# Attention part: completion tracking of the four per-unit stores to DRAM, and the waits that rest on it

A Trainium2 kernel in raw Bass, reviewed for correctness before it was run.

## The reference

~~~python
import numpy as np
import jax
import jax.numpy as jnp
def _softmax(x, axis=-1):
    return jax.nn.softmax(x, axis=axis)
def _gelu(x):
    return jax.nn.gelu(x, approximate=True)
def _silu(x):
    return jax.nn.silu(x)
def _sigmoid(x):
    return jax.nn.sigmoid(x)
def _layernorm(x, axis=-1, eps=1e-05):
    m = jnp.mean(x, axis=axis, keepdims=True)
    v = jnp.var(x, axis=axis, keepdims=True)
    return (x - m) / jnp.sqrt(v + eps)
def _scatter_add(tgt, idx, src, axis=0):
    return tgt.at[idx].add(src)
def _segment_sum(src, seg, n):
    return jax.ops.segment_sum(src, seg, n)
kernel_name = 'mk_macaron_d1_jaxref_r8_432e40'
def setup_inputs(seed: int=0):
    np.random.seed(seed)
    _w = jnp.asarray
    def _L0_attn_setup():
        import jax, jax.numpy as jnp
        import numpy as np
        B, S = (2, 128)
        HIDDEN = 256
        NUM_K, NUM_V = (16, 32)
        DK, DV = (128, 128)
        KCONV = 4
        EPS = 1e-06
        KEY_DIM = NUM_K * DK
        VAL_DIM = NUM_V * DV
        RATIO = NUM_V // NUM_K
        def _l2norm(x):
            return x * jax.lax.rsqrt(jnp.sum(x * x, axis=-1, keepdims=True) + 1e-06)
        key = jax.random.key(seed)
        ks = jax.random.split(key, 8)
        sc = lambda k, shape, s=0.02: jax.random.normal(k, shape, jnp.float32) * s
        return {'hidden_states': jax.random.normal(ks[0], (B, S, HIDDEN), jnp.float32), 'W_qkvz': sc(ks[1], (HIDDEN, 2 * KEY_DIM + 2 * VAL_DIM)), 'W_ba': sc(ks[2], (HIDDEN, 2 * NUM_V)), 'conv_weight': sc(ks[3], (2 * KEY_DIM + VAL_DIM, KCONV), 0.1), 'A_log': jnp.log(jax.random.uniform(ks[4], (NUM_V,), jnp.float32, 0.001, 16.0)), 'dt_bias': jnp.ones((NUM_V,), jnp.float32), 'norm_weight': jnp.ones((DV,), jnp.float32), 'W_out': sc(ks[5], (VAL_DIM, HIDDEN))}
    _L0_attn_in = _L0_attn_setup()
    def _L0_ffn_setup():
        import jax, jax.numpy as jnp
        import numpy as np
        E = 8
        TOP_K = 2
        D = 256
        M = 896
        B, S = (2, 256)
        key = jax.random.key(seed)
        kx, kg, k1, k2, k3 = jax.random.split(key, 5)
        x = jax.random.normal(kx, (B, S, D), dtype=jnp.float32)
        gate_w = jax.random.normal(kg, (D, E), dtype=jnp.float32) / np.sqrt(D)
        w1 = jax.random.normal(k1, (E, D, M), dtype=jnp.float32) / np.sqrt(D)
        w2 = jax.random.normal(k2, (E, M, D), dtype=jnp.float32) / np.sqrt(M)
        w3 = jax.random.normal(k3, (E, D, M), dtype=jnp.float32) / np.sqrt(D)
        return {'x': x, 'gate_w': gate_w, 'w1': w1, 'w2': w2, 'w3': w3}
    _L0_ffn_in = _L0_ffn_setup()
    _d = {'L0_attn_hidden_states': _L0_attn_in['hidden_states'], 'L0_attn_W_qkvz': _L0_attn_in['W_qkvz'], 'L0_attn_W_ba': _L0_attn_in['W_ba'], 'L0_attn_conv_weight': _L0_attn_in['conv_weight'], 'L0_attn_A_log': _L0_attn_in['A_log'], 'L0_attn_dt_bias': _L0_attn_in['dt_bias'], 'L0_attn_norm_weight': _L0_attn_in['norm_weight'], 'L0_attn_W_out': _L0_attn_in['W_out'], 'L0_ffn_gate_w': _L0_ffn_in['gate_w'], 'L0_ffn_w1': _L0_ffn_in['w1'], 'L0_ffn_w2': _L0_ffn_in['w2'], 'L0_ffn_w3': _L0_ffn_in['w3']}
    _x0 = _d['L0_attn_hidden_states']
    _d['L0_attn_hidden_states'] = jax.random.normal(jax.random.fold_in(jax.random.key(seed), 1), (8, 256, 256), dtype=_x0.dtype)
    del _x0
    return _d
def reference(L0_attn_hidden_states, L0_attn_W_qkvz, L0_attn_W_ba, L0_attn_conv_weight, L0_attn_A_log, L0_attn_dt_bias, L0_attn_norm_weight, L0_attn_W_out, L0_ffn_gate_w, L0_ffn_w1, L0_ffn_w2, L0_ffn_w3):
    def _L0_attn_ref(hidden_states, W_qkvz, W_ba, conv_weight, A_log, dt_bias, norm_weight, W_out):
        import jax, jax.numpy as jnp
        import numpy as np
        B, S = (2, 128)
        HIDDEN = 256
        NUM_K, NUM_V = (16, 32)
        DK, DV = (128, 128)
        KCONV = 4
        EPS = 1e-06
        KEY_DIM = NUM_K * DK
        VAL_DIM = NUM_V * DV
        RATIO = NUM_V // NUM_K
        def _l2norm(x):
            return x * jax.lax.rsqrt(jnp.sum(x * x, axis=-1, keepdims=True) + 1e-06)
        Bb, Ss, _ = hidden_states.shape
        qkvz = (hidden_states @ W_qkvz).reshape(Bb, Ss, NUM_K, 2 * DK + 2 * RATIO * DV)
        q = qkvz[..., :DK]
        k = qkvz[..., DK:2 * DK]
        v = qkvz[..., 2 * DK:2 * DK + RATIO * DV].reshape(Bb, Ss, NUM_V, DV)
        z = qkvz[..., 2 * DK + RATIO * DV:].reshape(Bb, Ss, NUM_V, DV)
        ba = (hidden_states @ W_ba).reshape(Bb, Ss, NUM_K, 2 * RATIO)
        b = ba[..., :RATIO].reshape(Bb, Ss, NUM_V)
        a = ba[..., RATIO:].reshape(Bb, Ss, NUM_V)
        mixed = jnp.concatenate([q.reshape(Bb, Ss, -1), k.reshape(Bb, Ss, -1), v.reshape(Bb, Ss, -1)], axis=-1)
        x = jnp.transpose(mixed, (0, 2, 1))
        x = jnp.pad(x, ((0, 0), (0, 0), (KCONV - 1, 0)))
        conv = jax.lax.conv_general_dilated(x, conv_weight[:, None, :], (1,), 'VALID', feature_group_count=x.shape[1], dimension_numbers=('NCH', 'OIH', 'NCH'))
        mixed = jax.nn.silu(jnp.transpose(conv, (0, 2, 1)))
        q = mixed[..., :KEY_DIM].reshape(Bb, Ss, NUM_K, DK)
        k = mixed[..., KEY_DIM:2 * KEY_DIM].reshape(Bb, Ss, NUM_K, DK)
        v = mixed[..., 2 * KEY_DIM:].reshape(Bb, Ss, NUM_V, DV)
        q = jnp.repeat(q, RATIO, axis=2)
        k = jnp.repeat(k, RATIO, axis=2)
        q = _l2norm(q) * DK ** (-0.5)
        k = _l2norm(k)
        g = -jnp.exp(A_log) * jax.nn.softplus(a + dt_bias)
        beta = jax.nn.sigmoid(b)
        def step(state, inp):
            qt, kt, vt, gt, bt = inp
            state = state * jnp.exp(gt)[..., None, None]
            pred = jnp.einsum('bhk,bhkv->bhv', kt, state)
            delta = (vt - pred) * bt[..., None]
            state = state + kt[..., None] * delta[..., None, :]
            out = jnp.einsum('bhk,bhkv->bhv', qt, state)
            return (state, out)
        xs = (q.transpose(1, 0, 2, 3), k.transpose(1, 0, 2, 3), v.transpose(1, 0, 2, 3), g.transpose(1, 0, 2), beta.transpose(1, 0, 2))
        state0 = jnp.zeros((Bb, NUM_V, DK, DV), jnp.float32)
        _, core = jax.lax.scan(step, state0, xs)
        core = core.transpose(1, 0, 2, 3)
        var = jnp.mean(core * core, axis=-1, keepdims=True)
        core = core * jax.lax.rsqrt(var + EPS) * norm_weight * jax.nn.silu(z)
        return core.reshape(Bb, Ss, VAL_DIM) @ W_out
    def _L0_ffn_ref(x, gate_w, w1, w2, w3):
        import jax, jax.numpy as jnp
        import numpy as np
        E = 8
        TOP_K = 2
        D = 256
        M = 896
        B, S = (2, 256)
        b, s, d = x.shape
        x_flat = x.reshape(-1, d)
        router_logits = x_flat @ gate_w
        router_probs = jax.nn.softmax(router_logits, axis=-1)
        topk_w, topk_idx = jax.lax.top_k(router_probs, TOP_K)
        topk_w = topk_w / jnp.sum(topk_w, axis=-1, keepdims=True)
        idx_flat = topk_idx.reshape(-1)
        sort_idx = jnp.argsort(idx_flat)
        x_rep_sort = jnp.take(x_flat, sort_idx // TOP_K, axis=0)
        group_sizes = jnp.bincount(idx_flat, length=E).astype(jnp.int32)
        h = jax.lax.ragged_dot(x_rep_sort, w1, group_sizes)
        h = jax.nn.silu(h) * jax.lax.ragged_dot(x_rep_sort, w3, group_sizes)
        out_sort = jax.lax.ragged_dot(h, w2, group_sizes)
        inv_sort_idx = jnp.argsort(sort_idx)
        out_rep = jnp.take(out_sort, inv_sort_idx, axis=0).reshape(-1, TOP_K, d)
        out = jnp.einsum('tkd,tk->td', out_rep, topk_w)
        return out.reshape(b, s, d)
    x = L0_attn_hidden_states
    x = x + 0.5 * _L0_ffn_ref(_layernorm(x, axis=-1), L0_ffn_gate_w, L0_ffn_w1, L0_ffn_w2, L0_ffn_w3)
    x = x + _L0_attn_ref(_layernorm(x, axis=-1), L0_attn_W_qkvz, L0_attn_W_ba, L0_attn_conv_weight, L0_attn_A_log, L0_attn_dt_bias, L0_attn_norm_weight, L0_attn_W_out)
    x = x + 0.5 * _L0_ffn_ref(_layernorm(x, axis=-1), L0_ffn_gate_w, L0_ffn_w1, L0_ffn_w2, L0_ffn_w3)
    return x
_drawn_inputs = setup_inputs
def setup_inputs(seed=0):
    import zlib
    import numpy as np
    out = dict(_drawn_inputs(seed))
    spreads = {'L0_attn_dt_bias': (1.0, 0.6), 'L0_attn_norm_weight': (1.0, 0.6)}
    factors = {'L0_attn_W_ba': 8.0, 'L0_attn_A_log': 4.494}
    for name, (base, spread) in spreads.items():
        noise = np.random.default_rng([zlib.crc32(name.encode()), seed]).standard_normal(out[name].shape)
        drawn = base * np.exp(spread * noise) if base else spread * noise
        out[name] = jnp.asarray(drawn.astype(out[name].dtype))
    for name, factor in factors.items():
        out[name] = (out[name] * factor).astype(out[name].dtype)
    return out
~~~

## The kernel before

This version passed the check below.

Parts that the change does not touch are left out, as marked.

~~~python
from contextlib import ExitStack
import concourse.bass as bass
from concourse import mybir
F32 = mybir.dt.float32
I32 = mybir.dt.int32
U32 = mybir.dt.uint32
ALU = mybir.AluOpType
ACT = mybir.ActivationFunctionType
AX_X = mybir.AxisListType.X
P = 128
BATCH, SEQ, D = 8, 256, 256
T = BATCH * SEQ
NT = T // P
KD = D // P
E, M = 8, 896
MJ = M // P
MH = M // 2
TILES = (2 * T + E * (P - 1)) // P
WSIZE = KD * M
WSLOT = 3 * WSIZE
RING = 3
GATHERS = 8
NK, NV = 16, 32
HV = NV // NK
BP = BATCH // 2
UNITS = NK * BP
Q4 = 4
N8 = Q4 * HV
UT = Q4 * P
KW = 2 * P + 2 * HV * P
KCONV = 4
ROWS_G = min(P, UNITS * N8)
GROUPS_G = UNITS * N8 // ROWS_G
LEVELS = (32,)
LAST = 64
BLK = 32
LN_EPS = 1e-5
EPS = 1e-6
DECAY_FLOOR = -120.0
# ... lines 40 to 43 left out
class Pools:
# ... lines 45 to 48 left out
    def sb(self, name, shape, dtype=F32):
        return self.ctx.enter_context(self.nc.sbuf_tensor(self.prefix + name, shape, dtype))
    def ps(self, name, shape):
        return self.ctx.enter_context(self.nc.psum_tensor(self.prefix + name, shape, F32))
    def dma_sem(self, name):
        return self.program.enter_context(self.nc.semaphore(self.prefix + name))
    def sem(self, name):
        handle = self.nc.alloc_semaphore(name=self.prefix + name)
# ... lines 57 to 59 left out
    def end_part(cls, nc):
# ... lines 61 to 65 left out
        for handle in cls.part:
            nc.release_semaphore(handle)
# ... lines 68 to 163 left out
def build_ffn(nc, c, x, xnT, gate_w, w1, w2, w3, rows_in, sums, prefix, first):
    ctx = ExitStack()
    with ctx:
# ... lines 167 to 362 left out
        with experts:
# ... lines 364 to 385 left out
            GROUPS = TILES // RING
# ... lines 387 to 392 left out
            with nc.Block() as block:
# ... lines 394 to 427 left out
                def _(pe):
# ... lines 429 to 471 left out
                    def group(i, first_group, last_group):
                        for b in range(RING):
                            off = offset(i, b)
                            counts = [entry(i, b, 1 + k, 48, 48 * E // 2) for k in range(2)]
                            before = (i, b - 1) if b else (i - 1, RING - 1)
                            has = not (first_group and b == 0)
                            off_before = offset(*before) if has else None
                            for k in range(2):
                                pe.wait_ge(loaded[k], counts[k])
# ... lines 481 to 484 left out
                            if not (last_group and b == RING - 1):
                                turn_x(*((i, b + 1) if b < RING - 1 else (i + 1, 0)))
                            if has:
                                down(*before, off_before)
# ... lines 489 to 493 left out
                def _(act):
# ... lines 495 to 505 left out
                    def group(i, first_group, last_group):
                        for b in range(RING):
                            silu(i, b, 0)
                            if not (first_group and b == 0):
                                copy_h(*((i, b - 1) if b else (i - 1, RING - 1)))
                            silu(i, b, 1)
                            if not (last_group and b == RING - 1):
                                copy_x(*((i, b + 1) if b < RING - 1 else (i + 1, 0)))
                    copy_x(0, 0)
                    grouped(act, group)
                    copy_h(GROUPS - 1, RING - 1)
                @block.vector
                def _(dve):
# ... lines 519 to 531 left out
                    def group(i, first_group, last_group):
                        for b in range(RING):
                            before = (i, b - 1) if b else (i - 1, RING - 1)
                            has = not (first_group and b == 0)
                            gated(i, b, 0)
# ... lines 537 to 552 left out
def build(nc, x_in, W_qkvz, W_ba, conv_weight, A_log, dt_bias, norm_weight, W_out, gate_w, w1, w2, w3, out,
          parts=("ffn", "attention", "ffn")):
    ctx = ExitStack()
    with ctx:
# ... lines 557 to 567 left out
        rows_in = nc.dram_tensor("rows_in", (T, D), F32, kind="Internal").ap()
        sums = nc.dram_tensor("sums", (T + P, D), F32, kind="Internal").ap()
# ... lines 570 to 572 left out
        for part in parts:
            if part == "ffn":
                build_ffn(nc, c, x, xnT, gate_w, w1, w2, w3, rows_in, sums, f"f{n}_", n == 0)
                pending = sums
                n += 1
            else:
                build_attention(nc, c, x, xnT, pending, W_qkvz, W_ba, conv_weight, A_log, dt_bias, norm_weight, W_out)
                pending = None
            Pools.end_part(nc)
        build_out(nc, c, sums, out)
def attention_front(nc, c, x, xnT, pending, tab, W_ba, A_log, dt_bias, steps_kept, steps_stored, begin_loads):
    ctx = ExitStack()
    with ctx:
# ... lines 586 to 606 left out
        g_turned, rows_exp, rows_ready = q.sem("g_turned"), q.sem("rows_exp"), q.sem("rows_ready")
        x_back = [q.dma_sem(f"x_back{k}") for k in range(4)] if pending is not None else []
        stats_done, moments_done = q.sem("stats_done"), q.sem("moments_done")
        rstd_done, xn_ready = q.sem("rstd_done"), q.sem("xn_ready")
# ... lines 611 to 613 left out
        with nc.Block() as block:
            @block.sync
            def _(sp):
                for group in range(4) if pending is not None else ():
                    part = slice(4 * group, 4 * group + 4)
                    sp.dma_start(x[:, part, :], pending[512 * group:512 * group + 512, :].rearrange("(t p) d -> p t d", p=P)).then_inc(x_back[group], 16)
# ... lines 620 to 693 left out
            def _(dve):
# ... lines 695 to 700 left out
                def moments(group):
# ... lines 702 to 706 left out
                    for t in part:
                        dve.wait_ge(stats_done, t + 1)
                        v.bn_aggr(mv[:, t, :], stats[:, t, :]).then_inc(moments_done, 1)
                def shift(group):
                    dve.wait_ge(moments_done, 4 * group + 4)
                    dve.wait_ge(rstd_done, 2 * group + 2)
# ... lines 713 to 724 left out
                for group in range(4):
                    moments(group)
                    if group:
                        shift(group - 1)
                shift(3)
                dve.wait_ge(spread, 1)
                for k in range(2):
# ... lines 732 to 759 left out
STAGE = {
# ... lines 761 to 774 left out
COUNTS = (3, 2, 2, 2, 2, 2, 1, 0, 2, 1, 1, 0, 2, 1, 1, 0)
STEPS = sum(COUNTS)
UP_READ = sum(COUNTS[:4 * 1 + 3])
FIRST, AFTER = -max(STAGE.values()), -min(STAGE.values())
FILL_SP_ORDER = (("blocks_out",), ("load_wo",), ("load_t",), ("load_vz",), ("load_steps",), ("blocks_in",),
                 ("load_d",), ("load_qk",), ("load_c",), ("spill",))
FILL_PE_ORDER = (("proj_qk", 0), ("proj_qk", 1), ("state",), ("project", 0), ("on_state", 0), ("proj_v", 2),
# ... lines 782 to 785 left out
FILL_ACT_ORDER = (("conv_v", 2), ("turn_copies", 0), ("turn_copies", 1), ("lift",), ("weigh", 0), ("z_gate", 0),
# ... lines 787 to 789 left out
FILL_DVE_ORDER = (("conv_v", 2), ("blocks", 0), ("add", 0), ("conv_v", 3), ("join",), ("blocks", 1), ("conv_qk", 0),
                  ("blocks", 2), ("conv_qk", 1), ("scan",), ("inv_x", 32), ("mix", 0), ("shape",), ("mix", 1),
                  ("inv_x", 64), ("blocks", 3), ("from_state",), ("add", 1))
FILL_POOL_ORDER = (("norm_scale",), ("scales",), ("diag",), ("low",), ("out_weights",))
SP_ORDER = (("load_wo",), ("blocks_out",), ("load_c",), ("load_d",), ("load_steps",), ("load_t",), ("blocks_in",),
            ("spill",), ("load_qk",), ("load_vz",))
PE_ORDER = (("inv_x", 32), ("solve", 0), ("proj_qk", 0), ("state",), ("inv_n",), ("proj_qk", 1), ("y_turn", 0),
# ... lines 797 to 799 left out
ACT_ORDER = (("weigh", 0), ("norm",), ("copy_state",), ("conv_qk", 0), ("inv_n",), ("y_copy", 0), ("conv_qk", 1),
# ... lines 801 to 803 left out
DVE_ORDER = (("inv_x", 32), ("blocks", 0), ("blocks", 1), ("conv_qk", 0), ("conv_qk", 1), ("inv_x", 64), ("add", 0),
             ("from_state",), ("add", 1), ("blocks", 2), ("blocks", 3), ("conv_v", 2), ("conv_v", 3), ("scan",),
             ("mix", 0), ("mix", 1), ("shape",), ("join",))
POOL_ORDER = (("scales",), ("diag",), ("out_weights",), ("norm_scale",), ("low",))
DRAIN_SP_ORDER = (("load_wo",), ("blocks_out",), ("load_c",), ("load_steps",), ("load_qk",), ("load_t",),
                  ("load_d",), ("blocks_in",), ("load_vz",), ("spill",))
DRAIN_PE_ORDER = (("solve", 0), ("inv_last",), ("inv_x", 32), ("state",), ("on_state", 0), ("on_state", 1),
# ... lines 811 to 814 left out
DRAIN_ACT_ORDER = (("weigh", 0), ("copy_state",), ("from_state",), ("y_copy", 0), ("y_copy", 1), ("norm",),
# ... lines 816 to 818 left out
DRAIN_DVE_ORDER = (("from_state",), ("inv_x", 32), ("blocks", 0), ("add", 0), ("conv_qk", 0), ("blocks", 1),
                   ("add", 1), ("conv_v", 2), ("conv_v", 3), ("scan",), ("inv_x", 64), ("mix", 0), ("mix", 1),
                   ("blocks", 2), ("conv_qk", 1), ("join",), ("shape",), ("blocks", 3))
DRAIN_POOL_ORDER = (("scales",), ("diag",), ("norm_scale",), ("out_weights",), ("low",))
BEFORE = {step: n for n, step in enumerate(PE_ORDER)}
def build_attention(nc, c, x, xnT, pending, W_qkvz, W_ba, conv_weight, A_log, dt_bias, norm_weight, W_out):
    ctx = ExitStack()
    with ctx:
        r = Pools(nc, ctx, "at_")
        tab = {n: r.sb("t_" + n, [P, UNITS * N8]) for n in ("g", "beta", "from_start", "to_end")}
        tab["minus_start"], tab["b"] = tab["g"], tab["beta"]
        tab.update({n: r.sb("t_" + n, [P, UNITS * Q4]) for n in ("vscale", "q_eps")})
        w_qk = [r.sb(f"w_qk{k}", [P, KD, 2 * P]) for k in range(2)]
        w_vz = r.sb("w_vz", [P, KD, KW - 2 * P])
# ... lines 833 to 836 left out
        QKL, VZL = 16 * 4, 16 * 4
# ... lines 838 to 856 left out
        steps_kept = nc.dram_tensor("steps_kept", (UNITS * N8, P), F32, kind="Internal").ap()
# ... lines 858 to 865 left out
        small = [r.sb(f"small{k}", [P, 32]) for k in range(2)]
        mt_made = r.sb("mt_made", [P, N8, P])
        pt_made = r.sb("pt_made", [P, N8, P])
        ks_made = r.sb("ks_made", [P, Q4, P])
        mt = [r.sb(f"mt{k}", [P, N8, P]) for k in range(2)]
        pt = [r.sb(f"pt{k}", [P, N8, P]) for k in range(2)]
# ... lines 872 to 891 left out
        bank = [r.ps(f"bank{k}", [P, 512]) for k in range(8)]
        proj_bank, inv_bank, gen = bank[0:2], bank[2:4], bank[4:8]
        def dram(name, shape):
            return nc.dram_tensor(name, shape, F32, kind="Internal").ap()
        mt_kept = dram("mt_kept", (NK * P, BP * N8, P))
        pt_kept = dram("pt_kept", (UNITS * P, N8 * P))
        ks_kept = dram("ks_kept", (UNITS * P, Q4 * P))
        qk_kept = dram("qk_kept", (UNITS * P, 4, P))
        blocks_kept = dram("blocks_kept", (NK * 2 * P, BLK * BLK))
        names = ("w_out_ready", "nw_ready", "qk_projected", "v_projected", "z_projected", "qk_free", "v_free", "z_free",
                 "acc_qk", "acc_v", "step_qk", "step_v", "qk_ready", "v_gated",
                 "ss_done", "scales_step", "vscale_ready", "b_ready",
                 "kscale_ready", "diag_ready", "decay_ready", "kk_done", "kq_done", "mt_ready",
                 "pt_ready", "v_turned", "qk_turned", "v_ready", "k_ready", "block_step", "low_ready",
                 "inv_zeroed", "w_up_ready",
                 "x_psum", "x_ready", "n_psum", "n_copied", "n_copied_t", "last_psum", "invT_ready",
                 "u_psum", "w_ready", "s_psum", "s_ready", "ks0_psum", "qs0_psum", "rhs_ready", "o_state_ready",
                 "o_psum", "joined", "lifted", "squared", "shape_step", "shape_ready", "y_ready", "y_turned", "yT_ready",
                 "out_psum", "added", "pool_passed")
        s = {n: r.sem(n) for n in names}
        s.update({n: r.dma_sem(n) for n in ("steps_loaded", "blocks_loaded",
                                            "blocks_stored")})
        s.update({n: [r.dma_sem(f"{n}{k}") for k in range(2)] for n in ("spilled", "c_loaded", "d_loaded")})
        s["t_loaded"] = [r.dma_sem(f"t_loaded{k}") for k in range(3)]
        SPILL, CL, TL, DL = 16 * 4, 16 * 4, 16 * 4, 16 * 3
        def two(u):
            return u[1] % 2
        def idx(u):
            return BP * u[0] + u[1]
        def of_two(u):
            return 2 * u[0] + u[1] // 2 + 1
        def shift(u, by):
            t = u[1] + by
            return u[0] + t // BP, t % BP
        def seen(u, at, of):
            return min(max(idx(u) - STAGE[at[0]] + STAGE[of[0]] + (BEFORE[of] < BEFORE[at]), 0), UNITS)
        def channels(u, ct):
            return qk[two(u)][:, ct, :] if ct < 2 else vT[:, ct - 2, :]
        def per_unit(name, u):
            return tab[name][:, bass.ds(N8 * idx(u), N8)]
        def per_chunk(name, u):
            return tab[name][:, bass.ds(Q4 * idx(u), Q4)]
        def chunk(n8, k):
            return n8.rearrange("p (b c v) m -> p b c v m", b=2, c=2)[:, :, k]
        def mt_rows(u):
            return mt_kept[bass.ds(P * u[0], P), N8 * u[1]:N8 * u[1] + N8, :]
        def unit_rows(kept, u):
            return kept[bass.ds(P * idx(u), P)]
        def walk(orders, steps):
            filling, steady, draining = orders
            for i in range(FIRST, UNITS + AFTER):
                for name, *args in filling if i < -STAGE["proj_v"] else steady if i < UNITS + FIRST else draining:
                    u = shift((i // BP, i % BP), STAGE[name])
                    if 0 <= idx(u) < UNITS:
                        steps[name](u, *args)
        with nc.Block() as block:
            @block.sync
            def _(sp):
# ... lines 950 to 953 left out
                    at_least(sp, s["qk_free"], 2 * idx(u))
                    qk_columns(sp, u[0] + 1)
                def load_steps(u):
                    at_least(sp, s["decay_ready"], idx(u))
                    if idx(u) == 0:
                        sp.wait_ge(steps_stored, 16)
                    row = steps_kept.rearrange("(u n) t -> u (n t)", n=N8)[bass.ds(idx(u), 1), :]
                    sp.dma_start(steps_e[:], row.to_broadcast([P, N8 * P])).then_inc(s["steps_loaded"], 16)
                def load_vz(u):
                    if u[1] != BP - 1 or u[0] == NK - 1:
                        return
                    sp.wait_ge(s["v_free"], 2 * (idx(u) + 1))
                    sp.wait_ge(s["z_projected"], 2 * (idx(u) + 1))
                    vz_columns(sp, u[0] + 1)
                def load_wo(u):
                    if u[1] != 1 or u[0] == NK - 1:
                        return
                    at_least(sp, s["out_psum"], 2 * BP * u[0])
                    out_rows(sp, u[0] + 1)
                def spill(u):
                    done = s["spilled"][two(u)]
                    sp.wait_ge(s["qk_ready"], 2 * idx(u) + 2)
                    late = qk[two(u)][:].rearrange("p a (b c m) -> p (a b) c m", b=2, c=2)[:, :, 1, :]
                    sp.dma_start(unit_rows(qk_kept, u), late).then_inc(done, 16)
                    sp.wait_ge(s["k_ready"], idx(u) + 1)
                    sp.dma_start(unit_rows(ks_kept, u), ks_made[:].rearrange("p n m -> p (n m)")).then_inc(done, 16)
                    sp.wait_ge(s["pt_ready"], idx(u) + 1)
                    sp.dma_start(unit_rows(pt_kept, u), pt_made[:].rearrange("p n m -> p (n m)")).then_inc(done, 16)
                    sp.wait_ge(s["mt_ready"], idx(u) + 1)
                    sp.dma_start(mt_rows(u), mt_made[:]).then_inc(done, 16)
                def blocks_in(u):
                    if u[1] != 0:
                        return
                    for k in range(2):
                        sp.wait_ge(s["spilled"][k], SPILL * (2 * u[0] + 2))
                    at_least(sp, s["block_step"], STEPS * (u[0] - 1) + UP_READ)
                    for a in range(P // BLK):
                        q = slice(BLK * a, BLK * a + BLK)
                        sp.dma_start(up[q], mt_kept[bass.ds(P * u[0] + BLK * a, BLK), :, q].rearrange("j n i -> n j i")).then_inc(s["blocks_loaded"], 16)
                def blocks_out(u):
                    if u[1] != 0:
                        return
                    sp.wait_ge(s["low_ready"], 2 * u[0] + 2)
                    for k, w in enumerate((w_ups[u[0] % 2], w_low)):
                        sp.dma_start(blocks_kept[bass.ds((2 * u[0] + k) * P, P), :], w[:].rearrange("p j i -> p (j i)")).then_inc(s["blocks_stored"], 16)
                def block_rows(u, k, a):
                    rows = blocks_kept[bass.ds((2 * u[0] + k) * P + BLK * a + N8 * u[1], N8), :]
                    return rows.rearrange("n (j i) -> j n i", i=BLK)
                def load_c(u):
                    done = s["c_loaded"][two(u)]
                    sp.wait_ge(s["spilled"][two(u)], SPILL * of_two(u))
                    sp.wait_ge(s["blocks_stored"], 32 * (u[0] + 1))
                    at_least(sp, s["x_psum"], 2 * (idx(u) - 1))
                    sp.wait_ge(s["inv_zeroed"], 1)
                    sp.dma_start(mt[two(u)][:], mt_rows(u)).then_inc(done, 16)
                    for a in range(3):
                        q, o = slice(BLK * a, BLK * a + BLK), BLK * (a % 2)
                        sp.dma_start(inv[two(u)][q, :, o:o + BLK], block_rows(u, 1, a)).then_inc(done, 16)
                def load_t(u):
                    sp.wait_ge(s["blocks_stored"], 32 * (u[0] + 1))
                    at_least(sp, s["u_psum"], 2 * (idx(u) - 2))
                    for a in range(P // BLK):
                        q = slice(BLK * a, BLK * a + BLK)
                        sp.dma_start(invT[idx(u) % 3][q, :, q], block_rows(u, 0, a)).then_inc(s["t_loaded"][idx(u) % 3], 16)
                def load_d(u):
                    done = s["d_loaded"][two(u)]
                    sp.wait_ge(s["spilled"][two(u)], SPILL * of_two(u))
                    at_least(sp, s["o_psum"], 2 * (idx(u) - 1))
                    sp.dma_start(pt[two(u)][:].rearrange("p n m -> p (n m)"), unit_rows(pt_kept, u)).then_inc(done, 16)
                    sp.dma_start(ks[two(u)][:].rearrange("p n m -> p (n m)"), unit_rows(ks_kept, u)).then_inc(done, 16)
                    sp.dma_start(late_qk[two(u)][:].rearrange("p a b m -> p (a b) m"), unit_rows(qk_kept, u)).then_inc(done, 16)
                walk((FILL_SP_ORDER, SP_ORDER, DRAIN_SP_ORDER), {"load_qk": load_qk, "load_vz": load_vz, "load_wo": load_wo, "spill": spill,
                          "blocks_in": blocks_in, "blocks_out": blocks_out, "load_c": load_c, "load_t": load_t,
                          "load_d": load_d, "load_steps": load_steps})
            @block.tensor
            def _(pe):
                te = nc.tensor
                def bank0_read(u, me):
                    at_least(pe, s["w_ready"], 2 * seen(u, me, ("solve", 0)) - 1)
                    at_least(pe, s["w_ready"], 2 * seen(u, me, ("solve", 1)))
                    at_least(pe, s["pt_ready"], seen(u, me, ("products", 1)))
                def bank1_read(u, me):
                    at_least(pe, s["s_ready"], seen(u, me, ("state",)))
                    at_least(pe, s["k_ready"], seen(u, me, ("turn", 1)))
                    at_least(pe, s["v_ready"], 2 * seen(u, me, ("turns", 0)) - 1)
                    at_least(pe, s["lifted"], seen(u, me, ("output", 0)))
                    at_least(pe, s["yT_ready"], 2 * seen(u, me, ("y_turn", 0)) - 1)
# ... lines 1041 to 1083 left out
                def turn(u, a):
                    pe.wait_ge(s["qk_ready"], 2 * idx(u) + 2)
                    (bank1_read if a else bank3_read)(u, ("turn", a))
                    for t in range(Q4):
                        tt = slice(P * t, P * t + P)
                        last = te.transpose(gen[1 if a else 3][:, tt], qk[two(u)][:, a, tt], c["ident"][:])
                    last.then_inc(s["qk_turned"], 1)
                def products(u, of):
                    me = ("products", of)
                    pe.wait_ge(s["qk_ready"], 2 * idx(u) + 2)
                    (bank0_read if of else bank2_read)(u, me)
                    q, k = qk[two(u)][:, 0, :], qk[two(u)][:, 1, :]
                    for t in range(Q4):
                        tt = slice(P * t, P * t + P)
                        last = te.matmul(gen[0 if of else 2][:, tt], k[:, tt], q[:, tt] if of else k[:, tt], start=True, stop=True)
                    last.then_inc(s["kq_done" if of else "kk_done"], 1)
                def turns(u, half):
                    pe.wait_ge(s["v_gated"], 2 * idx(u) + 2)
                    (bank3_read if half else bank1_read)(u, ("turns", half))
                    for t in (2 * half, 2 * half + 1):
                        for v in range(HV):
# ... lines 1105 to 1111 left out
                def inv_x(u, b):
                    m, w = mt[two(u)], inv[two(u)]
                    if b == 32:
                        pe.wait_ge(s["c_loaded"][two(u)], CL * of_two(u))
                        at_least(pe, s["x_ready"], 2 * idx(u))
                        for n in range(N8):
# ... lines 1118 to 1125 left out
                    for n in range(N8):
                        if idx(u):
                            last = last_of(shift(u, -1), n)
                            if n == N8 - 1:
                                last.then_inc(s["last_psum"], 1)
                        x64 = te.matmul(inv_bank[0][64:P, 64 * n:64 * n + 64], m[0:64, n, 64:P], w[0:64, n, :], start=True, stop=True)
                    x64.then_inc(s["x_psum"], 1)
                def inv_n(u):
                    pe.wait_ge(s["t_loaded"][idx(u) % 3], TL * (idx(u) // 3 + 1))
                    pe.wait_ge(s["x_ready"], 2 * idx(u) + 1)
                    at_least(pe, s["invT_ready"], idx(u) - 1)
# ... lines 1137 to 1153 left out
                def solve(u, ch):
                    if ch == 0:
                        pe.wait_ge(s["invT_ready"], idx(u) + 1)
                        pe.wait_ge(s["v_ready"], 2 * idx(u) + 2)
                    else:
                        pe.wait_ge(s["rhs_ready"], idx(u) + 1)
                    bank0_read(u, ("solve", ch))
# ... lines 1161 to 1166 left out
                def state_(u):
                    pe.wait_ge(s["w_ready"], 2 * idx(u) + 1)
                    pe.wait_ge(s["d_loaded"][two(u)], DL * of_two(u))
                    bank1_read(u, ("state",))
                    for b in range(2):
# ... lines 1172 to 1174 left out
                    last.then_inc(s["s_psum"], 1)
                def on_state(u, of):
                    pe.wait_ge(s["s_ready"], idx(u) + 1)
                    (bank3_read if of else bank2_read)(u, ("on_state", of))
                    for b in range(2):
                        last = te.matmul(gen[2 + of][:, 256 * b:256 * b + 256], late_qk[two(u)][:, 1 - of, b, :],
                                         state[:, 2 * b:2 * b + 2, :].rearrange("p n m -> p (n m)"), start=True, stop=True)
                    last.then_inc(s["qs0_psum" if of else "ks0_psum"], 1)
                def output(u, ch):
                    pe.wait_ge(s["d_loaded"][two(u)], DL * of_two(u))
                    pe.wait_ge(s["w_ready"], 2 * idx(u) + 1 + ch)
                    (bank2_read if ch else bank1_read)(u, ("output", ch))
                    for b in range(2):
                        for v in range(HV):
# ... lines 1189 to 1192 left out
                def y_turn(u, half):
                    pe.wait_ge(s["y_ready"], idx(u) + 1)
                    (bank3_read if half else bank1_read)(u, ("y_turn", half))
                    for m in range(4):
                        last = te.transpose(gen[1 + 2 * half][:, P * m:P * m + P], y[two(u)][:, 4 * half + m, :], c["ident"][:])
# ... lines 1198 to 1203 left out
                    at_least(pe, s["qk_free"], 2 * seen(u, me, ("proj_qk", half)) - 1 + half)
                    at_least(pe, s["v_free"], 2 * seen(u, me, ("proj_v", 2 + half)) - 1 + half)
                    at_least(pe, s["z_free"], 2 * seen(u, me, ("z", half)) - 1 + half)
                    at_least(pe, s["added"], 2 * idx(u) - 1 + half)
                    for t in range(2):
                        for v in range(HV):
                            last = te.matmul(proj_bank[half][:, 256 * t:256 * t + 256], yT[:, 2 * (2 * half + t) + v, :],
                                             w_out[u[0] % 2][:, v, :], start=(v == 0), stop=(v == HV - 1))
                    last.then_inc(s["out_psum"], 1)
                walk((FILL_PE_ORDER, PE_ORDER, DRAIN_PE_ORDER), {"proj_qk": proj_qk, "proj_v": proj_v, "z": z, "turn": turn,
                          "products": products, "turns": turns,
                          "inv_x": inv_x, "inv_n": inv_n, "inv_last": inv_last,
                          "solve": solve, "state": state_, "on_state": on_state, "output": output, "y_turn": y_turn,
                          "project": project})
            @block.scalar
            def _(act):
                sc = nc.scalar
                def conv_qk(u, ct):
                    act.wait_ge(s["qk_projected"], 2 * idx(u) + ct + 1)
                    at_least(act, s["kq_done"], idx(u) - 1)
                    at_least(act, s["spilled"][two(u)], SPILL * (of_two(u) - 1))
                    sc.activation(channels(u, ct), proj_bank[ct][:], ACT.Copy, scale=taps_qk[u[0] % 2][:, ct, 3:4]).then_inc(s["acc_qk"], 1)
                def conv_v(u, ct):
                    v = ct - 2
                    act.wait_ge(s["v_projected"], 2 * idx(u) + v + 1)
                    at_least(act, s["v_turned"], 2 * idx(u))
                    sc.activation(channels(u, ct), proj_bank[v][:], ACT.Copy, scale=taps_v[:, v, 3:4]).then_inc(s["acc_v"], 1)
                def gate_qk(u, ct):
                    act.wait_ge(s["qk_free"], 2 * idx(u) + ct + 1)
                    sc.activation(channels(u, ct), channels(u, ct), ACT.Silu).then_inc(s["qk_ready"], 1)
                def gate_v(u, ct):
                    v = ct - 2
                    act.wait_ge(s["v_free"], 2 * idx(u) + v + 1)
                    sc.activation(channels(u, ct), channels(u, ct), ACT.Silu).then_inc(s["v_gated"], 1)
                def z_gate(u, half):
                    act.wait_ge(s["z_projected"], 2 * idx(u) + 1 + half)
                    at_least(act, s["y_ready"], idx(u) - 3)
                    sc.activation(zs[u[1]][:, 4 * half:4 * half + 4, :].rearrange("p n m -> p (n m)"), proj_bank[half][:],
                                  ACT.Silu).then_inc(s["z_free"], 1)
                def turn(u, a):
                    act.wait_ge(s["qk_turned"], 2 * idx(u) + 2 - a)
                    at_least(act, s["ss_done"], 2 * idx(u) + 1 - a)
                    at_least(act, s["b_ready"], idx(u) - 1)
                    src = gen[1 if a else 3]
                    for t in range(Q4):
                        last = sc.activation(squares[:, t, :], src[:, P * t:P * t + P], ACT.Square,
                                             accum_out=small[two(u)][:, 4 * a + t:4 * a + t + 1])
                    last.then_inc(s["ss_done"], 1)
                def ks_(u):
                    act.wait_ge(s["qk_turned"], 2 * idx(u) + 1)
                    act.wait_ge(s["kscale_ready"], idx(u) + 1)
                    at_least(act, s["spilled"][1 - two(u)], SPILL * of_two(shift(u, -1)))
                    for b in range(2):
                        for v in range(HV):
                            last = sc.activation(ks_made[:, 2 * b + v, :], gen[1][:, 2 * P * b:2 * P * b + P], ACT.Copy,
                                                 scale=small[two(u)][:, 24 + 4 * b + v:25 + 4 * b + v])
                    last.then_inc(s["k_ready"], 1)
                def turn_copies(u, half):
                    act.wait_ge(s["v_turned"], 2 * idx(u) + half + 1)
                    act.wait_ge(s["vscale_ready"], idx(u) + 1)
                    at_least(act, s["u_psum"], 2 * (idx(u) - 1))
                    for t in (2 * half, 2 * half + 1):
                        last = sc.activation(vr[two(u)][:, 2 * t:2 * t + 2, :].rearrange("p n m -> p (n m)"),
                                             gen[1 + 2 * (t // 2)][:, 256 * (t % 2):256 * (t % 2) + 256],
                                             ACT.Copy, scale=tab["vscale"][:, bass.ds(Q4 * idx(u) + t, 1)])
                    last.then_inc(s["v_ready"], 1)
                def inv_n(u):
                    act.wait_ge(s["n_psum"], idx(u) + 1)
                    sc.copy(inv[two(u)][32:64, :, 0:32], inv_bank[1][32:64, 0:256].rearrange("p (n m) -> p n m", m=32)).then_inc(s["n_copied"], 1)
                    for q in (slice(0, 32), slice(64, 96)):
                        last = sc.copy(invT[idx(u) % 3][q, :, q.start + 32:q.start + 64],
                                       inv_bank[1][q, 0:256].rearrange("p (n m) -> p n m", m=32))
# ... lines 1276 to 1316 left out
            def _(dve):
# ... lines 1318 to 1326 left out
                            ins.then_inc(s[step], 1)
                            dve.wait_ge(s[step], before + back)
                    return ins
                def conv_qk(u, ct):
                    dve.wait_ge(s["acc_qk"], 2 * idx(u) + ct + 1)
                    filter_rows(channels(u, ct), proj_bank[ct][:], taps_qk[u[0] % 2][:, ct, :], "step_qk",
                                4 * idx(u) + 2 * ct).then_inc(s["qk_free"], 1)
                def conv_v(u, ct):
                    v = ct - 2
                    dve.wait_ge(s["acc_v"], 2 * idx(u) + v + 1)
                    filter_rows(channels(u, ct), proj_bank[v][:], taps_v[:, v, :], "step_v",
                                4 * idx(u) + 2 * v).then_inc(s["v_free"], 1)
                def scan(u):
                    dve.wait_ge(s["steps_loaded"], 16 * (idx(u) + 1))
                    dve.wait_ge(s["diag_ready"], idx(u) + 1)
                    v_.tensor_tensor_scan(decay[:].rearrange("p n m -> p (n m)"), steps_e[:],
                                          decay[:].rearrange("p n m -> p (n m)"), 0.0, ALU.mult, ALU.add).then_inc(s["decay_ready"], 1)
                def mix(u, of):
                    dve.wait_ge(s["decay_ready"], idx(u) + 1)
                    dve.wait_ge(s["kq_done" if of else "kk_done"], idx(u) + 1)
                    at_least(dve, s["spilled"][1 - two(u)], SPILL * of_two(shift(u, -1)))
                    both = gen[0 if of else 2][:].rearrange("p (t m) -> p t m", m=P).unsqueeze(2).to_broadcast([P, Q4, HV, P])
                    v_.tensor_tensor((pt_made if of else mt_made)[:].rearrange("p (t v) m -> p t v m", v=HV), both,
                                     decay[:].rearrange("p (t v) m -> p t v m", v=HV),
                                     ALU.mult).then_inc(s["pt_ready" if of else "mt_ready"], 1)
                def blocks(u, piece):
                    kh, part = u
                    w_up = w_ups[kh % 2]
                    n = [STEPS * kh + sum(COUNTS[:4 * part + piece])]
                    if not COUNTS[4 * part + piece]:
                        return
                    at_least(dve, s["block_step"], n[0])
                    def mark(ins):
                        n[0] = n[0] + 1
                        ins.then_inc(s["block_step"], 1)
                    def link(ins):
                        mark(ins)
                        dve.wait_ge(s["block_step"], n[0])
                    def triple(at, rows, cols, deep):
                        return terms[:, at:at + rows * cols * deep].rearrange("p (j i k) -> p j i k", i=cols, k=deep)
                    def left(m, j, k, rows, cols, deep):
# ... lines 1368 to 1409 left out
                    if (part, piece) == (0, 0):
                        dve.wait_ge(s["blocks_loaded"], 16 * (P // BLK) * (kh + 1))
                        dve.wait_ge(s["w_up_ready"], 1)
                        at_least(dve, s["blocks_stored"], 32 * (kh - 1))
                        flat = slice(1, BLK * BLK, 2 * BLK + 2)
                        link(v_.tensor_scalar(w_up[:].rearrange("p j i -> p (j i)")[:, flat],
# ... lines 1416 to 1427 left out
                    elif (part, piece) == (1, 2):
                        at_least(dve, s["blocks_stored"], 32 * kh)
                        v_.tensor_copy(up_turned[:], up[:, 0:16, 16:32].rearrange("p k i -> p i k"))
                        mark(v_.tensor_copy(w_low[:, 16:32, 16:32], w_up[:, 16:32, 16:32].rearrange("p k i -> p i k")))
# ... lines 1432 to 1441 left out
                    elif (part, piece) == (3, 1):
                        mark(wide_cols(8, 8, 16))
                    else:
                        mark(sum_cols(8, 8, 16))
                def inv_x(u, b):
                    dve.wait_ge(s["x_psum"], 2 * idx(u) + (1 if b == 32 else 2))
                    if b == 64:
                        at_least(dve, s["last_psum"], idx(u))
                    q, to = (slice(0, P), xb32) if b == 32 else (slice(64, P), xb64)
                    v_.tensor_scalar(to[q], inv_bank[0][q, 0:N8 * b].rearrange("p (n m) -> p n m", m=b), -1.0, None,
                                     ALU.mult).then_inc(s["x_ready"], 1)
# ... lines 1453 to 1484 left out
            def _(pool):
# ... lines 1486 to 1516 left out
                def low(u):
                    if u[1] != BP - 1:
                        return
                    pool.wait_ge(s["block_step"], STEPS * (u[0] + 1))
# ... lines 1521 to 1565 left out
_INS = ['L0_attn_hidden_states', 'L0_attn_W_qkvz', 'L0_attn_W_ba', 'L0_attn_conv_weight', 'L0_attn_A_log',
        'L0_attn_dt_bias', 'L0_attn_norm_weight', 'L0_attn_W_out', 'L0_ffn_gate_w', 'L0_ffn_w1', 'L0_ffn_w2',
        'L0_ffn_w3']
def kernel(**inputs):
# ... lines 1570 to 1575 left out
    for name in _INS:
        a = _np.ascontiguousarray(inputs[name])
        arrays[f"in_{name}_dram"] = a
        args.append(nc.dram_tensor(f"in_{name}_dram", a.shape, _mybir.dt.from_np(a.dtype), kind="ExternalInput").ap())
    args.append(nc.dram_tensor("out_0_dram", (BATCH, SEQ, D), _mybir.dt.float32, kind="ExternalOutput").ap())
# ... lines 1581 to 1584 left out
~~~

## The change

Each attention unit stores four things to DRAM: the late half of q and k, the scaled keys, and the two decay-weighted product matrices. The change gives each kind of store its own completion semaphore in place of one count per unit parity that covered all four. Each consumer, whether it refills a staging buffer or reloads from DRAM, then waits only for the store it depends on. Buffer reuse and reloads can start earlier, and no data movement changes.

~~~diff
--- before.py
+++ after.py
@@ -908,13 +908,13 @@
                  "u_psum", "w_ready", "s_psum", "s_ready", "ks0_psum", "qs0_psum", "rhs_ready", "o_state_ready",
                  "o_psum", "joined", "lifted", "squared", "shape_step", "shape_ready", "y_ready", "y_turned", "yT_ready",
                  "out_psum", "added", "pool_passed")
         s = {n: r.sem(n) for n in names}
-        s.update({n: r.dma_sem(n) for n in ("steps_loaded", "blocks_loaded",
-                                            "blocks_stored")})
-        s.update({n: [r.dma_sem(f"{n}{k}") for k in range(2)] for n in ("spilled", "c_loaded", "d_loaded")})
+        s.update({n: r.dma_sem(n) for n in ("steps_loaded", "blocks_loaded", "blocks_stored",
+                                            "ks_stored", "pt_stored", "mt_stored")})
+        s.update({n: [r.dma_sem(f"{n}{k}") for k in range(2)] for n in ("qk_stored", "c_loaded", "d_loaded")})
         s["t_loaded"] = [r.dma_sem(f"t_loaded{k}") for k in range(3)]
-        SPILL, CL, TL, DL = 16 * 4, 16 * 4, 16 * 4, 16 * 3
+        CL, TL, DL = 16 * 4, 16 * 4, 16 * 3
         def two(u):
             return u[1] % 2
         def idx(u):
             return BP * u[0] + u[1]
@@ -970,23 +970,21 @@
                         return
                     at_least(sp, s["out_psum"], 2 * BP * u[0])
                     out_rows(sp, u[0] + 1)
                 def spill(u):
-                    done = s["spilled"][two(u)]
                     sp.wait_ge(s["qk_ready"], 2 * idx(u) + 2)
                     late = qk[two(u)][:].rearrange("p a (b c m) -> p (a b) c m", b=2, c=2)[:, :, 1, :]
-                    sp.dma_start(unit_rows(qk_kept, u), late).then_inc(done, 16)
+                    sp.dma_start(unit_rows(qk_kept, u), late).then_inc(s["qk_stored"][two(u)], 16)
                     sp.wait_ge(s["k_ready"], idx(u) + 1)
-                    sp.dma_start(unit_rows(ks_kept, u), ks_made[:].rearrange("p n m -> p (n m)")).then_inc(done, 16)
+                    sp.dma_start(unit_rows(ks_kept, u), ks_made[:].rearrange("p n m -> p (n m)")).then_inc(s["ks_stored"], 16)
                     sp.wait_ge(s["pt_ready"], idx(u) + 1)
-                    sp.dma_start(unit_rows(pt_kept, u), pt_made[:].rearrange("p n m -> p (n m)")).then_inc(done, 16)
+                    sp.dma_start(unit_rows(pt_kept, u), pt_made[:].rearrange("p n m -> p (n m)")).then_inc(s["pt_stored"], 16)
                     sp.wait_ge(s["mt_ready"], idx(u) + 1)
-                    sp.dma_start(mt_rows(u), mt_made[:]).then_inc(done, 16)
+                    sp.dma_start(mt_rows(u), mt_made[:]).then_inc(s["mt_stored"], 16)
                 def blocks_in(u):
                     if u[1] != 0:
                         return
-                    for k in range(2):
-                        sp.wait_ge(s["spilled"][k], SPILL * (2 * u[0] + 2))
+                    sp.wait_ge(s["mt_stored"], 16 * BP * (u[0] + 1))
                     at_least(sp, s["block_step"], STEPS * (u[0] - 1) + UP_READ)
                     for a in range(P // BLK):
                         q = slice(BLK * a, BLK * a + BLK)
                         sp.dma_start(up[q], mt_kept[bass.ds(P * u[0] + BLK * a, BLK), :, q].rearrange("j n i -> n j i")).then_inc(s["blocks_loaded"], 16)
@@ -1000,9 +998,9 @@
                     rows = blocks_kept[bass.ds((2 * u[0] + k) * P + BLK * a + N8 * u[1], N8), :]
                     return rows.rearrange("n (j i) -> j n i", i=BLK)
                 def load_c(u):
                     done = s["c_loaded"][two(u)]
-                    sp.wait_ge(s["spilled"][two(u)], SPILL * of_two(u))
+                    sp.wait_ge(s["mt_stored"], 16 * (idx(u) + 1))
                     sp.wait_ge(s["blocks_stored"], 32 * (u[0] + 1))
                     at_least(sp, s["x_psum"], 2 * (idx(u) - 1))
                     sp.wait_ge(s["inv_zeroed"], 1)
                     sp.dma_start(mt[two(u)][:], mt_rows(u)).then_inc(done, 16)
@@ -1016,9 +1014,11 @@
                         q = slice(BLK * a, BLK * a + BLK)
                         sp.dma_start(invT[idx(u) % 3][q, :, q], block_rows(u, 0, a)).then_inc(s["t_loaded"][idx(u) % 3], 16)
                 def load_d(u):
                     done = s["d_loaded"][two(u)]
-                    sp.wait_ge(s["spilled"][two(u)], SPILL * of_two(u))
+                    sp.wait_ge(s["pt_stored"], 16 * (idx(u) + 1))
+                    sp.wait_ge(s["ks_stored"], 16 * (idx(u) + 1))
+                    sp.wait_ge(s["qk_stored"][two(u)], 16 * of_two(u))
                     at_least(sp, s["o_psum"], 2 * (idx(u) - 1))
                     sp.dma_start(pt[two(u)][:].rearrange("p n m -> p (n m)"), unit_rows(pt_kept, u)).then_inc(done, 16)
                     sp.dma_start(ks[two(u)][:].rearrange("p n m -> p (n m)"), unit_rows(ks_kept, u)).then_inc(done, 16)
                     sp.dma_start(late_qk[two(u)][:].rearrange("p a b m -> p (a b) m"), unit_rows(qk_kept, u)).then_inc(done, 16)
@@ -1220,9 +1220,9 @@
                 sc = nc.scalar
                 def conv_qk(u, ct):
                     act.wait_ge(s["qk_projected"], 2 * idx(u) + ct + 1)
                     at_least(act, s["kq_done"], idx(u) - 1)
-                    at_least(act, s["spilled"][two(u)], SPILL * (of_two(u) - 1))
+                    at_least(act, s["qk_stored"][two(u)], 16 * (of_two(u) - 1))
                     sc.activation(channels(u, ct), proj_bank[ct][:], ACT.Copy, scale=taps_qk[u[0] % 2][:, ct, 3:4]).then_inc(s["acc_qk"], 1)
                 def conv_v(u, ct):
                     v = ct - 2
                     act.wait_ge(s["v_projected"], 2 * idx(u) + v + 1)
@@ -1251,9 +1251,9 @@
                     last.then_inc(s["ss_done"], 1)
                 def ks_(u):
                     act.wait_ge(s["qk_turned"], 2 * idx(u) + 1)
                     act.wait_ge(s["kscale_ready"], idx(u) + 1)
-                    at_least(act, s["spilled"][1 - two(u)], SPILL * of_two(shift(u, -1)))
+                    at_least(act, s["ks_stored"], 16 * idx(u))
                     for b in range(2):
                         for v in range(HV):
                             last = sc.activation(ks_made[:, 2 * b + v, :], gen[1][:, 2 * P * b:2 * P * b + P], ACT.Copy,
                                                  scale=small[two(u)][:, 24 + 4 * b + v:25 + 4 * b + v])
@@ -1343,9 +1343,9 @@
                                           decay[:].rearrange("p n m -> p (n m)"), 0.0, ALU.mult, ALU.add).then_inc(s["decay_ready"], 1)
                 def mix(u, of):
                     dve.wait_ge(s["decay_ready"], idx(u) + 1)
                     dve.wait_ge(s["kq_done" if of else "kk_done"], idx(u) + 1)
-                    at_least(dve, s["spilled"][1 - two(u)], SPILL * of_two(shift(u, -1)))
+                    at_least(dve, s["pt_stored" if of else "mt_stored"], 16 * idx(u))
                     both = gen[0 if of else 2][:].rearrange("p (t m) -> p t m", m=P).unsqueeze(2).to_broadcast([P, Q4, HV, P])
                     v_.tensor_tensor((pt_made if of else mt_made)[:].rearrange("p (t v) m -> p t v m", v=HV), both,
                                      decay[:].rearrange("p (t v) m -> p t v m", v=HV),
                                      ALU.mult).then_inc(s["pt_ready" if of else "mt_ready"], 1)
~~~

## The check

The check is the build for the chip, then a run in the instruction-level simulator with its race detector on. The run must end, and the outputs must be finite and agree with the reference within bounds. The ways it can end:

A. it passes
B. a data race: two accesses to the same memory (SBUF, PSUM or DRAM) that nothing orders, a PSUM bank conflict among them
C. a semaphore race: a wait that different increments can meet, or an increment or clear that is not ordered with a wait and can change what the wait sees
D. deadlock or hang: instructions wait on each other for ever, whether the build finds the cycle, the simulator stops, or the run times out
E. NaN or inf turns up in an output or on the way
F. wrong values: finite, but they differ from the reference by more than the check allows
G. a read of memory that was never written or still holds another tile's data, or an access out of bounds
H. the build refuses the kernel: no space, an operand or instruction that the hardware rules do not allow, or a check of the builder such as low-precision accumulation
I. the chip stops the program with an error

## The review, before the run

**Counts.** `UNITS` = 16·4 = 64. `ks_stored`, `pt_stored` and `mt_stored` each receive one +16 per unit, so after unit `u` they hold 16·(idx+1), ending at 1024. The old parity counters reached 64·32 = 2048. `qk_stored[k]` receives +16 per unit of its parity. `of_two(u) = 2*u[0] + u[1]//2 + 1` counts those units including `u`, because `BP` = 4 is even.

**Two stores in flight on one semaphore.** This is the main hazard of dropping the parity split, since partial counts from two DMAs could meet one wait.
- `ks_stored`: `ks_(u)` waits `16 * idx(u)` before writing `ks_made`. SP issues the store only after `k_ready >= idx(u)+1`, so store u follows the completion of store u-1.
- `pt_stored` and `mt_stored`: `mix(u, of)` waits `s["pt_stored" if of else "mt_stored"], 16 * idx(u)` and then raises `pt_ready` or `mt_ready`, which SP waits on. `of` = 1 writes `pt_made` and `of` = 0 writes `mt_made`, so the pairing is right.
- `qk_stored[two(u)]`: `conv_qk(u)` waits 16·(of_two−1), the store of u-2. The next store on that semaphore needs `qk_ready` = 2·idx+2, which comes after that wait.

At most one DMA is outstanding per semaphore, so every wait value has one meaning.

**Staging reuse.** `ks_made`, `pt_made` and `mt_made` are single buffers. In the code shown, only their own store reads them, and the next writer waits for exactly that store. `qk[two(u)]` is rewritten by ACT, then by DVE behind `acc_qk`, then by `gate_qk` behind `qk_free`. All of these follow the ACT wait.

**Reloads.**
- `blocks_in` reads `mt_kept` for all four units of a head and waits `16 * BP * (u[0] + 1)`: 64 for head 0, exactly four stores.
- `load_c` reads only `mt_rows(u)` and `blocks_kept`. It waits `mt_stored` and `blocks_stored`.
- `load_d` reads `pt_kept`, `ks_kept` and `qk_kept`, and waits for all three stores.

**Lost transitive ordering.** SP still executes the `qk_ready`, `k_ready`, `pt_ready` and `mt_ready` waits in `spill(u)`, so SP loses only the completions of DMAs it does not need. `mix` and `ks_` lose indirect knowledge of other engines, but their PSUM and scale inputs have direct waits (`kk_done`/`kq_done`, `qk_turned`, `kscale_ready`).

**Least trusted place: ACT `conv_qk`.** The old wait covered the `mt` store of u-2, hence `mt_ready`, hence `kk_done`. It therefore proved that `products(u-2, 0)` had finished reading `qk`. What remains is `kq_done >= idx(u)-1` and `qk_projected`.
- `kq_done` covers `products(u-2, 0)` if PE issues product 0 before product 1. Part of the PE order is not shown, but every DVE order places `("mix", 0)` before `("mix", 1)`, which suits that order.
- Independently, `qk_projected` for u covers all PE work issued before `proj_qk(u)`. With two `qk` buffers, the products of u-2 should lie in an earlier PE trip.
- The transposes of u-2 are covered the same way, and also by ACT's own `qk_turned` waits in `turn`, provided those precede `conv_qk(u)`.

**Deadlock.** Every new wait is implied by the wait it replaces, and no instruction order changes, so no new cycle can form.

**Build.** There are three more semaphores: five new ones in place of two. The 60 named ones plus about 20 DMA ones sit under the 256 on the core, of which some are reserved, even with earlier parts' DMA semaphores still held. The names are new under the `at_` prefix. No `spilled` or `SPILL` remains in the visible code.

**Values, NaN, bounds.** Shapes, access patterns and arithmetic are untouched. First-trip waits of zero go through `at_least`, as similar waits did before.

Chances: A 0.89, B 0.06, C 0.01, D 0.01, E 0.002, F 0.01, G 0.005, H 0.01, I 0.003.

Forecast: A

## The result

The version passed the check. It also gave the right result on a Trainium2 chip.

## Why

The change narrows waits, so it holds only if each narrowed wait still covers the access behind it and each count has one meaning. The run ended with right values and no race reported.

**One store in flight per semaphore.** The Trainium skill ("DMA: Bandwidth & Descriptors") says two DMAs in flight on one semaphore can fill each other's count. The new counters avoid this.
- For `pt_stored` and `mt_stored`, DVE runs `at_least(dve, s["pt_stored" if of else "mt_stored"], 16 * idx(u))` in `mix(u, of)` and then raises `pt_ready` or `mt_ready`. SP waits for that at `idx(u) + 1` before it issues the store. Store u is therefore issued only after store u-1 has fully landed.
- `ks_stored` works the same way through `ks_` and `k_ready`.

**Why `qk_stored` keeps a pair.** `conv_qk(u)` waits `16 * (of_two(u) - 1)`, which is the store of u-2. Nothing in that chain waits for the store of u-1, so the stores of u-1 and u may overlap. With one semaphore and a wait of 16·(idx−1), early increments from the store of u-1 could stand in for late ones from u-2. That slip would be a semaphore race (not run).

**Staging buffers.** `ks_made`, `pt_made` and `mt_made` are single buffers, and each writer waits for its own kind of store. Swapping the two names in `mix` would make its wait for `mt_made` name the `pt` store, which SP issues first, in place of its own store (not run). `pt_made` would stay covered, since each DVE order runs `("mix", 0)`, with its wait, before `("mix", 1)`. The first trip is safe, because 16·0 equals the old value: `of_two` of unit (−1, 3) is −2 + 1 + 1 = 0.

**Reads back from DRAM.**
- `load_d` reads three kept tensors and waits for three counters. The same page says stores on one queue need not finish in issue order.
- `blocks_in` reads all four units of a head. It waits `16 * BP * (u[0] + 1)`, 64 for head 0, which is four stores. A count one unit short could leave the last unit's rows unordered (not run).
- `load_c` reads `mt_rows(u)` and `blocks_kept`, and waits for `mt_stored` and `blocks_stored`.

**Ordering that came along for free.** The old wait in `conv_qk` also proved that the `mt` store of u-2 was done, hence `mix(u-2, 0)`, hence `products(u-2, 0)`, which reads `qk`. Of the four stores of u-2, the new wait proves only the `qk` one. The visible remainder is `at_least(act, s["kq_done"], idx(u) - 1)`, which proves that `products(u-2, 1)` is complete, and `qk_projected`, which proves PE work issued before that projection. Matmuls complete in program order, so either covers `products(u-2, 0)` if PE issues it earlier. ACT's `turn` waits on `qk_turned` do the same for the transposes if they stand earlier in ACT's stream.

**No new cycle.** The new `ks_stored`, `pt_stored` and `mt_stored` counts span both parities, while an old wait named one. They still ask for nothing new. The old `mix` and `ks_` already waited for all stores of u-1, so the completion of store u implied every earlier store of that kind.

**What is not settled.** The pass shows that the `qk` reuse is ordered as far as the race detector sees, but not which of the remaining waits carries it. No run with one of those waits removed is shown, and no timing is shown, so the earlier start is unmeasured.

## On a chip

The simulator pass leaves open how stores overlap in time on the chip, where up to 16 DMA engines finish one transfer independently; this rests on the Trainium skill's "DMA: Bandwidth & Descriptors". The version also gave the right result on a Trainium2 chip, which supports the ordering but does not rule out a rare interleaving. How closely the simulator models partial increments rests on nothing shown.

## The review in hindsight

The forecast was right. The deciding step was the check that "At most one DMA is outstanding per semaphore, so every wait value has one meaning", worked through for all four kinds of store. The review also asked what the old, wider wait had proved by accident. It singled out `conv_qk` as the place to trust least, and named the waits that remain there.

One step was thinner than it looked. "Every new wait is implied by the wait it replaces" was stated without an argument. The old counter covered one parity and the new `mt_stored` count covers both, so the implication is not immediate. It holds because the old `mix` and `ks_` waited for the previous unit's stores before refilling their buffers, a link the review did not spell out.

## What to carry to other kernels

When a shared completion counter is split into narrower ones, list what each old wait also proved, and find the line that still proves it. For each new DMA semaphore, show that the next transfer cannot be issued before the previous one has fully landed, or that each wait asks for the total of all transfers in flight; where neither holds, keep one semaphore per buffer in flight. A reader of several stored tensors needs waits that cover the completion of each, because the issue order of DMAs on one queue does not give their completion order.
